# A change to a kernel

A Trainium2 kernel in raw Bass. Each change is traced through the code before it is run; then its result is given, and at the end why.

## The inputs

From the reference program:

~~~python
kernel_name = 'mk_xattn_ffn_d2_seqx_r4_e4d80d'
~~~

The reference program's inputs, by name, type and shape:

~~~text
x: float32 [2, 1024, 256]
ctx_768: float32 [2, 77, 192]
mask_BxS2_bk0: bool [2, 77]
L0_xattn_Wq: float32 [256, 256]
L0_xattn_bq: float32 [256]
L0_xattn_Wk: float32 [192, 256]
L0_xattn_bk: float32 [256]
L0_xattn_Wv: float32 [192, 256]
L0_xattn_bv: float32 [256]
L0_xattn_Wo: float32 [256, 256]
L0_xattn_bo: float32 [256]
L0_ffn_W1: float32 [1024, 256]
L0_ffn_b1: float32 [1024]
L0_ffn_W2: float32 [256, 1024]
L0_ffn_b2: float32 [256]
L1_xattn_ln_x_g: float32 [192]
L1_xattn_ln_x_b: float32 [192]
L1_xattn_ln_l_g: float32 [256]
L1_xattn_ln_l_b: float32 [256]
L1_xattn_qn_g: float32 [64]
L1_xattn_kn_g: float32 [64]
L1_xattn_Wq: float32 [256, 256]
L1_xattn_Wkv: float32 [512, 192]
L1_xattn_Wlkv: float32 [512, 256]
L1_xattn_Wo: float32 [256, 256]
L1_xattn_bo: float32 [256]
L1_ffn_gate_w: float32 [8, 256]
L1_ffn_gate_b: float32 [8]
L1_ffn_w1: float32 [8, 256, 1024]
L1_ffn_b1: float32 [8, 1024]
L1_ffn_w3: float32 [8, 256, 1024]
L1_ffn_b3: float32 [8, 1024]
L1_ffn_w2: float32 [8, 512, 256]
L1_ffn_b2: float32 [8, 256]
L1_ffn_sw1: float32 [256, 1024]
L1_ffn_sb1: float32 [1024]
L1_ffn_sw3: float32 [256, 1024]
L1_ffn_sb3: float32 [1024]
L1_ffn_sw2: float32 [512, 256]
L1_ffn_sb2: float32 [256]
~~~

## The kernel

This version passes the check below. Parts that the changes do not touch are left out, as marked.

~~~python
import concourse.bass as bass
from concourse import mybir
from contextlib import ExitStack
import numpy as np
_INS = ['x', 'ctx_768', 'mask_BxS2_bk0', 'L0_xattn_Wq', 'L0_xattn_bq', 'L0_xattn_Wk', 'L0_xattn_bk', 'L0_xattn_Wv',
        'L0_xattn_bv', 'L0_xattn_Wo', 'L0_xattn_bo', 'L0_ffn_W1', 'L0_ffn_b1', 'L0_ffn_W2', 'L0_ffn_b2',
        'L1_xattn_ln_x_g', 'L1_xattn_ln_x_b', 'L1_xattn_ln_l_g', 'L1_xattn_ln_l_b', 'L1_xattn_qn_g', 'L1_xattn_kn_g',
        'L1_xattn_Wq', 'L1_xattn_Wkv', 'L1_xattn_Wlkv', 'L1_xattn_Wo', 'L1_xattn_bo', 'L1_ffn_gate_w', 'L1_ffn_gate_b',
        'L1_ffn_w1', 'L1_ffn_b1', 'L1_ffn_w3', 'L1_ffn_b3', 'L1_ffn_w2', 'L1_ffn_b2', 'L1_ffn_sw1', 'L1_ffn_sb1',
        'L1_ffn_sw3', 'L1_ffn_sb3', 'L1_ffn_sw2', 'L1_ffn_sb2']
class Chain:
    def __init__(self, eng, sem):
        self.eng, self.sem, self.base, self.n, self.at, self.per = eng, sem, 0, 0, None, 0
    def loop(self, at, per):
        self.at, self.per, self.n = at, per, 0
# ... lines 16 to 27 left out
def program(nc, ins, out):
    f32, bf16, i32, f32r = mybir.dt.float32, mybir.dt.bfloat16, mybir.dt.int32, mybir.dt.float32r
    ALU, ACT, AX = mybir.AluOpType, mybir.ActivationFunctionType, mybir.AxisListType
    P = 128
    B, S, D = ins['x'].shape
    SK, DC = ins['ctx_768'].shape[1:]
    T = B * S // P
    TB = S // P
    KC = D // P
    SKB = B * SK
    HID = ins['L0_ffn_W1'].shape[0]
    HC = HID // P
    DH = ins['L1_xattn_qn_g'].shape[0]
    NH = D // DH
# ... lines 42 to 44 left out
    I = I2 // 2
# ... lines 46 to 51 left out
    LN_EPS, RMS_EPS, QB, QEPS = 1e-5, 1e-8, 127.0, 1e-5
    MAGIC = 12582912.0
# ... lines 54 to 60 left out
    NB = 2 * I2 + D
    ctx = ExitStack()
    with ctx:
        ctx.enter_context(nc.allow_non_contiguous_dma(reason="short bias columns"))
        def sb(name, shape, dt=f32):
            return ctx.enter_context(nc.sbuf_tensor(name, shape, dt))
        def sem(name):
            return ctx.enter_context(nc.semaphore(name))
# ... lines 69 to 75 left out
        early.enter_context(nc.sbuf_tensor("early_rest", [P, SHARED_AT * WEXP - SPLIT], f32))
        split = lambda name: [early.enter_context(nc.sbuf_tensor(f"{name}{u}", [P, KW], f32r)) for u in range(B)]
        q_hi = split("q_hi")
        q_lo = split("q_lo")
        k_hl = split("k_hl")
# ... lines 81 to 84 left out
        small = sb("small", [P, 800])
# ... lines 86 to 105 left out
        h_f = [scr.take(HID) for _ in range(2)]
        h_q = [scr.take(HID, dt=bf16) for _ in range(2)]
# ... lines 108 to 115 left out
        first = scr.at
# ... lines 117 to 144 left out
        xn = ax.take(4 * D, 4)
        xnT = ax.take(KC * 512, KC)
        xq = [ax.take(D, dt=bf16) for _ in range(2)]
# ... lines 148 to 164 left out
        bias_f = aux[:, 0:NB]
# ... lines 166 to 168 left out
        ones_b = sb("ones_b", [P, P], bf16)
        before = sb("before", [P, P], bf16)
        bias_b = sb("bias_b", [96, NB], bf16)
# ... lines 172 to 175 left out
        root_a, root_s, root_t, rstd = (sm.take(T * 2 * NH + 2 * NH) for _ in range(4))
# ... lines 177 to 183 left out
        qg, kg = cols[:, 14:15], cols[:, 15:16]
        wsum, wsc, winv = cols[:, 16:18], cols[:, 18:20], cols[:, 20:22]
        amax, aden, arow = cols[:, 22:24], cols[:, 24:26], cols[:, 26:28]
        hmax, hden, hrow = cols[:, 28:30], cols[:, 30:32], cols[:, 32:34]
        yden = cols[:, 34:36]
        maskc_u = sb("maskc_u", [SK, B], i32)
        mask_row = sb("mask_row", [1, SKB], bf16)
        mask_col = sb("mask_col", [SK, B])
        mx4, sums4 = sm.take(4), sm.take(4)
        mx8 = sm.take(TB)
        negm = sm.take(TB)
        p0T = xnT[:, 0, :]
        banks = ctx.enter_context(nc.psum_tensor("banks", [P, 8 * 512], f32))
        pb = [banks[:, n * 512:(n + 1) * 512] for n in range(8)]
# ... lines 198 to 213 left out
        hot = sb("hot", [96, SLOTS], bf16)
        eno_i = sb("eno_i", [P, 1], i32)
        eno, eno_sh = sb("eno", [P, 1]), sb("eno_sh", [P, 1])
        names = """ld_x ld_l0 ld_ffn ld_l1 ld_route ld_shared ld_e0 ld_mid ld_late ld_last const prep_full prep_free ctx_n w_abs
# ... lines 218 to 224 stand in the diff
            zero xdram scat
            """.split()
        s = {n: sem(n) for n in names}
        st_in = [sem(f"ym_in{u}") for u in range(2)]
# ... lines 229 to 235 left out
        NLD = {}
# ... lines 237 to 241 left out
        def _(sp):
            def load(dst, src, to):
                sp.dma_start(dst, src).then_inc(s[to], 16)
                NLD[to] = NLD.get(to, 0) + 16
            load(l0_wq[:], W['L0_xattn_Wq'].rearrange("(c p) n -> p c n", p=P), 'ld_l0')
            load(ctx_sb[0:SK], W['ctx_768'].rearrange("b k c -> k b c"), 'ld_l0')
            for dst, w in ((l0_wk, 'L0_xattn_Wk'), (l0_wv, 'L0_xattn_Wv')):
                load(dst[:, 0, :], W[w][0:P, :], 'ld_l0')
                load(dst[0:DCR, 1, :], W[w][P:DC, :], 'ld_l0')
            load(l0_wo[:], W['L0_xattn_Wo'].rearrange("(c p) n -> p c n", p=P), 'ld_l0')
            for dst, w in ((bk0, 'L0_xattn_bk'), (bv0, 'L0_xattn_bv'), (bq0, 'L0_xattn_bq')):
                load(dst, W[w].rearrange("(c p) -> p c", p=P), 'ld_l0')
# ... lines 254 to 259 left out
            for dst, w in ((lg, 'L1_xattn_ln_l_g'), (lb, 'L1_xattn_ln_l_b')):
                load(dst, W[w].rearrange("(c p) -> p c", p=P), 'ld_l1')
            for dst, w in ((xg, 'L1_xattn_ln_x_g'), (xb, 'L1_xattn_ln_x_b')):
                load(dst[:, 0:1], W[w][0:P].rearrange("(p a) -> p a", a=1), 'ld_l1')
                load(dst[0:DCR, 1:2], W[w][P:DC].rearrange("(p a) -> p a", a=1), 'ld_l1')
            for dst, w in ((qg, 'L1_xattn_qn_g'), (kg, 'L1_xattn_kn_g')):
                for r in range(0, P, DH):
                    load(dst[r:r + DH], W[w].rearrange("(p a) -> p a", a=1), 'ld_l1')
# ... lines 268 to 305 left out
            sp.wait_ge(s['r_bias'], 1)
            def tiles(k, n, src, dst):
                def turn(t, u, first):
                    if not first:
                        sp.wait_ge(m[k]['xinT_full'], t - 1)
                    sp.dma_start(x_in[u], src[bass.ds(t * P, P), :]).then_inc(m_x[k][u], 16)
                def store(t, u):
# ... lines 313 to 315 left out
                    sp.dma_start(dst[bass.ds(t * P, P), :], y_sb[u]).then_inc(m_st[k][u], 16)
                turn(0, 0, True)
                turn(1, 1, True)
                with sp.Fori(0, (n - 2) // 2) as i:
# ... lines 320 to 340 left out
        def _(pool):
# ... lines 342 to 345 left out
            g.memset(ones_b[:], 1.0)
# ... lines 347 to 350 left out
            link(g.affine_select(out=before[:], in_=ones_b[:], compare_op=ALU.is_gt, fill=0.0, base=0,
                                 pattern=[[1, P]], channel_multiplier=-1))
            link(g.memset(mv[:], 1.0))
            link(g.memset(ctxT[:], 0.0))
            link(g.memset(woT[:], 0.0))
# ... lines 356 to 366 stand in the diff
                                x_sb[:, bass.ds(t, 1), :].rearrange("p a d -> p (a d)"),
                                bo1_all[:], ALU.add).then_inc(s['l_bo'], 1)
            pool.wait_ge(s['l_bo'], T)
            pool.wait_ge(s['l_free'], 1)
            g.memset(bias_f, 0.0).then_inc(s['r_zero'], 1)
            for u in range(2):
                link(g.memset(k_hl[u][:, S + SK:KW].bitcast(f32), 0.0))
                link(g.memset(k_hi[u][DH:DA, 0:S + SK].bitcast(f32), 1.0))
                link(g.memset(vh[u][:, :, DH:DA], 1.0))
            def head(n, h, b):
                if n is not None:
                    pool.wait_ge(s['a_o'], n - 1)
                pool.wait_ge(s['a_hi'], 5 if n is None and b == 0 else 10 if n is None else n * 5 + 5)
                col = h * DH + 2 * D
                g.tensor_copy(vh[b][:, 0:TB, 0:DH], qkv[:, b * TB:(b + 1) * TB, bass.ds(col, DH)])
                g.tensor_copy(vh[b][0:SK, TB, 0:DH], ckv[0:SK, b, bass.ds(h * DH + D, DH)]).then_inc(s['a_v'], 1)
# ... lines 383 to 399 stand in the diff
                                 pattern=[[1, E], [-1, E]], channel_multiplier=0))
            g.iota(slot_no[:], pattern=[[1, SLOTS]], base=0, channel_multiplier=0,
                   allow_small_or_imprecise_dtypes=True).then_inc(s['r_table'], 1)
            pool.wait_ge(s['zero'], 16 * SLOTS)
            for t in range(T):
                pool.wait_ge(s['r_x'], t + 1)
                g.tensor_copy(xm[:, t, :], xn[:, t % 4, :]).then_inc(s['r_xm'], 1)
            def folded(dst, src):
                n = E // 2
                while n > 1:
                    link(g.tensor_tensor(src[:, :, 0:n], src[:, :, 0:n], src[:, :, n:2 * n], ALU.add))
                    n //= 2
                link(g.tensor_tensor(dst.unsqueeze(2), src[:, :, 0:1], src[:, :, 1:2], ALU.add))
            pool.wait_ge(s['r_start'], 1)
            link(g.tensor_tensor(row[:], pos[:, 0:T, :], tstart.unsqueeze(1).to_broadcast([P, T, E]), ALU.add))
# ... lines 415 to 424 left out
            def routed(e):
                at = e * WEXP
                for off, w, c in ((OFF1, W['L1_ffn_w1'], KC), (OFF3, W['L1_ffn_w3'], KC), (OFF2, W['L1_ffn_w2'], IC)):
                    n = w.shape[-1]
# ... lines 429 to 435 left out
            def pick(dst, t, sem):
                g.tensor_copy(dst[0:96, :], hot[:, bass.ds(t, 1)].to_broadcast([96, P])).then_inc(m[1][sem], 1)
# ... lines 438 to 463 left out
        def _(pe):
            mm = nc.tensor.matmul
# ... lines 466 to 475 left out
            pe.wait_ge(s['ld_l0'], NLD['ld_l0'])
# ... lines 477 to 509 left out
            def turn_w1(kc):
                pe.wait_ge(s['f_pre'], 1)
# ... lines 512 to 515 left out
            def turn_w2(half):
                pe.wait_ge(s['f_pre'], 2)
# ... lines 518 to 523 left out
            def turn_wq():
                pe.wait_ge(s['ld_l1'], NLD['ld_l1'])
# ... lines 526 to 566 left out
            def weights_sums():
                pe.wait_ge(s['w_abs'], 1)
                mm(pb[2][:, 510:512], ones[:], wsum, start=True, stop=True).then_inc(s['w_sum'], 1)
# ... lines 570 to 610 left out
            def ffn_in(t, u, first):
                pe.wait_ge(s['f_xq'], t + 1)
# ... lines 613 to 615 left out
                last.then_inc(s['f_xqT_full'], 1)
                pe.wait_ge(s['f_xqT'], t + 1)
                if not first:
                    pe.wait_ge(s['f_acc'], t - 1)
# ... lines 620 to 623 left out
                last.then_inc(s['f_h'], 1)
            def ffn_out(t, u):
                pe.wait_ge(s['f_hq'], t + 1)
# ... lines 627 to 629 left out
                last.then_inc(s['f_hqT_full'], 1)
                pe.wait_ge(s['f_hqT'], t + 1)
                pe.wait_ge(s['f_yout'], t)
                for hc in range(HC):
                    last = mm(pb[6][:, 0:D], h_qT[u][:, hc, :], w2T[:, hc, :], start=hc == 0, stop=hc == HC - 1)
                last.then_inc(s['f_y'], 1)
# ... lines 636 to 638 left out
            with pe.Fori(0, (T - 2) // 2) as i:
# ... lines 640 to 643 left out
            def proj_in(t, u):
                pe.wait_ge(s['l_xh'], t + 1)
                pe.wait_ge(s['l_xT'], t)
                for kc in range(KC):
                    last = tr(pb[0][:, kc * P:(kc + 1) * P], xn[:, u, kc * P:(kc + 1) * P], ident[:])
                last.then_inc(s['l_xT_full'], 1)
            def proj(t, u, first):
                pe.wait_ge(s['l_xT'], t + 1)
                if not first:
                    pe.wait_ge(s['l_qk'], t - 1)
                    pe.wait_ge(s['l_v'], t - 1)
                for o, a, n in ((pb[1 + 2 * u], 0, 2 * D), (pb[2 + 2 * u], 2 * D, D)):
                    for kc in range(KC):
                        last = mm(o[:, 0:n], xnT[:, kc, u * P:(u + 1) * P], wT[:, kc, a:a + n], start=kc == 0, stop=kc == KC - 1)
# ... lines 658 to 663 left out
            with pe.Fori(0, (T - 4) // 2) as i:
# ... lines 665 to 670 left out
            TP = pb[7]
            KTILES = [(c * P, P) for c in range(TB)] + [(S, SK)]
            NU = 2 * len(KTILES)
            flat = lambda v: v.rearrange("p a b -> p (a b)")
# ... lines 675 to 684 stand in the diff
                        last = tr(TP[:, j * P:(j + 1) * P], src[:, (k % 2) * 4 + j, :], ident[:])
# ... lines 686 to 699 stand in the diff
                    pe.wait_ge(s['a_negm'], n + 1)
                claim(use + half)
                for j in range(4):
                    last = mm(TP[DH:DA, j * P:(j + 1) * P], negm[:, half * 4 + j:half * 4 + j + 1], ident[:], start=True, stop=True)
                last.then_inc(s['t_full'], 1)
            def scores(n, b, q):
                c, half = divmod(q, 2)
                a, w = KTILES[c]
                if q >= 2 or not isinstance(n, int) or n > 0:
                    pe.wait_ge(s['a_p'], n * NU + (q - 1))
                cols = slice(half * 512, (half + 1) * 512)
                mm(pb[3 + q % 2][0:w, :], k_hl[b][:, a:a + w], q_hi[b][:, cols], start=True, stop=False)
                mm(pb[3 + q % 2][0:w, :], k_hi[b][0:DA, a:a + w], q_lo[b][0:DA, cols], start=False, stop=True)\
                    .then_inc(s['a_s_full'], 1)
            def values(n, b, q):
# ... lines 715 to 717 left out
                mm(pb[5 + half][0:DA, :], vh[b][0:w, c, :], pT[q % 3][0:w, :], start=c == 0,
                   stop=c == len(KTILES) - 1).then_inc(s['a_pv'], 1)
            def joined(n, h, use, b, t):
                if t == 0:
                    pe.wait_ge(s['a_o'], n + 1)
                claim(use + t)
                mm(TP[:, 0:D + 1], oT[b][0:DA, t * P:(t + 1) * P], flat(woT[0:DA, bass.ds(h, 1), :]), start=True, stop=True)\
                    .then_inc(s['t_full'], 1)
            def step(n, b, h_last, use, first, last):
                pe.wait_ge(s['t_free'], use)
                pe.wait_ge(s['a_khi'], n + 1)
                pe.wait_ge(s['a_v'], n + 1)
                out_at = use if last else use + 5
                minus_at = use + 5 if first else use + 5 + TB
                scores(n, b, 0)
                for q in range(NU):
                    if q + 1 < NU:
                        scores(n, b, q + 1)
                    if q == 0 and not first:
                        pe.wait_ge(s['a_o'], n)
                    values(n, b, q)
                    if q < 5 and not last:
                        turned(n + 1, use, 1 - b, q)
                    if 5 <= q < 5 + TB:
                        if not last:
                            maxima(n + 1, use, 1 - b, q - 5)
                        if not first:
                            joined(n - 1, h_last, out_at, 1 - b, q - 5)
                    if q in (15, 16) and not last:
                        minus(n + 1, minus_at, q - 15)
# ... lines 748 to 757 stand in the diff
            with pe.Fori(0, NH - 1) as i:
                step(i * 2 + 1, 1, i, i * (2 * USES) + (USES - 1), False, False)
                step(i * 2 + 2, 0, i, i * (2 * USES) + (2 * USES - 1), False, False)
            end = (HEADS - 1) * USES - 1
            step(HEADS - 1, 1, NH - 1, end, False, True)
            for t in range(TB):
                joined(HEADS - 1, NH - 1, end + TB, 1, t)
            GATES, PLACES = slice(0, T * E), T * E
            with pe.Fori(0, T // 4) as i:
                for u in range(4):
                    t = i * 4 + u
                    pe.wait_ge(s['r_x'], t + 1)
                    for kc in range(KC):
                        last = tr(pb[u][:, kc * P:(kc + 1) * P], xn[:, u, kc * P:(kc + 1) * P], ident[:])
                    last.then_inc(s['r_xT_full'], 1)
                for u in range(4):
                    t = i * 4 + u
                    pe.wait_ge(s['r_xT'], t + 1)
                    for kc in range(KC):
                        last = mm(pb[7][:, bass.ds(t * E, E)], xnT[:, kc, u * P:(u + 1) * P], gateT[:, kc, :],
                                  start=kc == 0, stop=kc == KC - 1)
                    last.then_inc(s['r_logit'], 1)
            def places():
                pe.wait_ge(s['r_sel'], 1)
                o = pb[7][:, PLACES:PLACES + (T + 1) * E]
                mm(o[:, 0:T * E], before[:], flat(sel_b), start=True, stop=False)
                mm(o[:, T * E:], ones_b[:], sel_b[:, 0, :], start=False, stop=False)
                for t in range(T):
                    n = T - max(t, 1)
                    later = o[:, (t + 1) * E:(t + 1 + n) * E].rearrange("p (a b) -> p a b", a=n)
                    last = mm(later, ones_b[:], sel_b[:, t:t + 1, :].to_broadcast([P, n, E]), start=False, stop=t == T - 1)
                last.then_inc(s['r_pos_full'], 1)
            def mixture(k, n, where, hot_of, split, between):
# ... lines 791 to 809 left out
                def second(t, u, at):
# ... lines 811 to 816 left out
                    mm(pb[6][:, 0:D], hot_of(u)[1], bias_b[:, 2 * I2:NB], start=False, stop=True).then_inc(m[k]['y'], 1)
                def step(t, u, turn, at_before, at, more):
                    first = at_before is None
# ... lines 820 to 848 left out
            pe.wait_ge(s['ld_shared'], NLD['ld_shared'])
            pe.wait_ge(s['r_bias'], 1)
            pe.wait_ge(s['r_hot_sh'], 1)
            mixture(0, T, lambda t: SHARED_AT * WEXP, lambda u: (hot_sh[:], hot_sh[:]), PLACES_AT, places)
            pe.wait_ge(s['ld_e0'], NLD['ld_e0'])
            pe.wait_ge(s['ld_mid'], NLD['ld_mid'])
# ... lines 855 to 859 left out
            mixture(1, SLOTS, slot_at, lambda u: (hot_t[u][0:96, :], hot_y[u][0:96, :]), (OTHERS - 1) // 2,
                    lambda: pe.wait_ge(s['ld_last'], NLD['ld_last']))
        @block.scalar
        def _(act):
# ... lines 864 to 908 left out
            def tokens0(it):
                act.wait_ge(s['g_xnT_full'], it + 1)
                a(xnT[:, 0, :], pb[0][:], ACT.Copy)
                a(xnT[:, 1, :], pb[1][:], ACT.Copy).then_inc(s['g_xnT'], 1)
            tokens0(0)
            for it in range(T // 4):
# ... lines 915 to 917 left out
                a(flat(p0), flat(p0), ACT.Exp, scale=SCALE0).then_inc(s['g_p'], 1)
# ... lines 919 to 921 left out
            def ffn_T(t, u):
                act.wait_ge(s['f_xqT_full'], t + 1)
                a(xqT[u][:].rearrange("p a b -> p (a b)"), pb[7][:].bitcast(bf16)[:, 0:D], ACT.Copy).then_inc(s['f_xqT'], 1)
            def ffn_act(t, u):
                act.wait_ge(s['f_acc'], t + 1)
                a(h_f[u], h_f[u], ACT.Gelu).then_inc(s['f_amax'], 1)
            def ffn_quant(t, u):
                act.wait_ge(s['f_hqT_full'], t + 1)
                a(h_qT[u][:].rearrange("p a b -> p (a b)"), pb[4 + u][:].bitcast(bf16), ACT.Copy).then_inc(s['f_hqT'], 1)
            ffn_T(0, 0)
            with act.Fori(0, (T - 2) // 2) as i:
# ... lines 933 to 943 left out
            def proj_T(t, u, first):
                act.wait_ge(s['l_xT_full'], t + 1)
                if not first:
                    act.wait_ge(s['l_qkv'], t - 1)
                for kc in range(KC):
                    last = a(xnT[:, kc, u * P:(u + 1) * P], pb[0][:, kc * P:(kc + 1) * P], ACT.Identity,
                             scale=lg[:, kc:kc + 1], bias=lb[:, kc:kc + 1])
                last.then_inc(s['l_xT'], 1)
            def proj_qk(t, u):
                act.wait_ge(s['l_qkv'], t + 1)
                act.wait_ge(s['const'], 2)
                a(qkv[:, bass.ds(t, 1), 0:2 * D].rearrange("p a d -> p (a d)"), pb[1 + 2 * u][:], ACT.Copy)\
# ... lines 956 to 958 left out
            with act.Fori(0, (T - 2) // 2) as i:
                for u in range(2):
                    proj_qk(i * 2 + u, u)
                    proj_T(i * 2 + (2 + u), u, False)
            proj_qk(T - 2, 0)
            proj_qk(T - 1, 1)
# ... lines 965 to 976 stand in the diff
            def step(n, b, use, first, last):
                minus_at = use + 5 if first else use + 5 + TB
                for q in range(NU):
                    act.wait_ge(s['a_s_full'], n * NU + (q + 1))
                    if q >= 3 or not first:
                        act.wait_ge(s['a_pv'], n * NU + (q - 2))
                    if q < 2 * TB:
# ... lines 984 to 986 left out
                    if 1 <= q <= 5 and not last:
                        high(n + 1, use, 1 - b, q - 1)
                    if q in (16, 17) and not last:
                        minus(minus_at, 1 - b, q - 16)
                act.wait_ge(s['a_pv'], n * NU + NU)
# ... lines 992 to 998 stand in the diff
            with act.Fori(0, NH - 1) as i:
                step(i * 2 + 1, 1, i * (2 * USES) + (USES - 1), False, False)
                step(i * 2 + 2, 0, i * (2 * USES) + (2 * USES - 1), False, False)
            step(HEADS - 1, 1, (HEADS - 1) * USES - 1, False, True)
            root(T)
            with act.Fori(0, T // 4) as i:
                for u in range(4):
# ... lines 1006 to 1008 left out
                    a(xnT[:, :, u * P:(u + 1) * P], pb[u][:, 0:D].rearrange("p (a b) -> p a b", a=KC), ACT.Copy).then_inc(s['r_xT'], 1)
            act.wait_ge(s['r_e'], 1)
            a(score[:], score[:], ACT.Exp).then_inc(s['r_exp'], 1)
            def mixture(k, n):
                def tokens(t, u):
                    act.wait_ge(m[k]['xinT_full'], t + 1)
                    a(x_inT[u][:].rearrange("p a b -> p (a b)"), pb[4][:, 0:D], ACT.Copy).then_inc(m[k]['xinT'], 1)
                def lifted(t, side):
                    act.wait_ge(m[k]['prod'], t * 2 + (1 + side))
                    act.wait_ge(m[k]['lined' if side else 'gated'], t)
                    a(lift[side], pb[2 * side + 1][:], ACT.Copy).then_inc(m[k]['lifted'], 1)
                def hidden(t):
                    act.wait_ge(m[k]['hT_full'], t + 1)
                    a(h_moeT[:].rearrange("p a b -> p (a b)"), pb[5][:], ACT.Copy).then_inc(m[k]['hT'], 1)
                def result(t, u, turn):
                    act.wait_ge(m_st[k][u], turn * 16)
                    act.wait_ge(m[k]['y'], t + 1)
                    a(y_sb[u], pb[6][:, 0:D], ACT.Copy).then_inc(m[k]['ysb'], 1)
                def step(t, u, turn, first, more):
                    lifted(t, 0)
                    if not first:
                        hidden(t - 1)
                    act.wait_ge(m[k]['gated'], t + 1)
                    a(sig, gate, ACT.Sigmoid, scale=ALPHA).then_inc(m[k]['sigd'], 1)
                    lifted(t, 1)
                    if more:
                        tokens(t + 1, 1 - u)
                    if not first and k == 1:
                        result(t - 1, 1 - u, turn)
                tokens(0, 0)
# ... lines 1039 to 1051 left out
        def _(ve):
# ... lines 1053 to 1070 left out
            ve.wait_ge(s['ld_x'], NLD['ld_x'])
# ... lines 1072 to 1079 left out
            ve.wait_ge(s['ld_l0'], NLD['ld_l0'])
# ... lines 1081 to 1083 left out
            v.tensor_scalar(root_a[:, 0:T + B], mv[:, :, 1], LN_EPS, None, ALU.add).then_inc(s['root_in'], 1)
# ... lines 1085 to 1102 left out
            def magnitudes():
# ... lines 1104 to 1107 left out
                ve.wait_ge(s['ld_ffn'], NLD['ld_ffn'])
                v.tensor_reduce(wsum[:, 0:1], w1_raw[:], AX.XY, ALU.add, apply_absolute_value=True)
                v.tensor_reduce(wsum[:, 1:2], w2_raw[:], AX.XY, ALU.add, apply_absolute_value=True).then_inc(s['w_abs'], 1)
            def ternary(k):
# ... lines 1112 to 1116 left out
                link(v.tensor_scalar(raw[:], raw[:], winv[:, k:k + 1], MAGIC, ALU.mult, ALU.add))
                link(v.tensor_scalar(raw[:], raw[:], MAGIC, 1.0, ALU.subtract, ALU.min))
                v.tensor_scalar(q, raw[:], -1.0, None, ALU.max).then_inc(s['f_pre'], 1)
            def masks():
                ve.wait_ge(s['ld_l1'], NLD['ld_l1'])
                v.tensor_scalar(mask_row[:], mask_u[0:1, :], BIG, -BIG, ALU.mult, ALU.add)
                link(v.tensor_scalar(mask_col[:], maskc_u[:], BIG, -BIG, ALU.mult, ALU.add))
# ... lines 1124 to 1126 left out
            for it in range(T // 4):
                ve.wait_ge(s['g_sc'], it + 1)
                sc = pb[2][:, 0:4 * SK].rearrange("p (a b) -> p a b", a=4)
                link(v.tensor_reduce(mx4, sc, AX.X, ALU.max))
                v.tensor_tensor(p0[:], sc, mx4.unsqueeze(2).to_broadcast([P, 4, SK]), ALU.subtract).then_inc(s['g_sh'], 1)
# ... lines 1132 to 1134 left out
                link(v.tensor_reduce(sums4, p0[:], AX.X, ALU.add))
# ... lines 1136 to 1140 left out
                for u in range(4):
                    t = it * 4 + u
                    last = v.scalar_tensor_tensor(x_sb[:, t, :], pb[4 + u // 2][:, (u % 2) * D:(u % 2 + 1) * D],
                                                  sums4[:, u:u + 1], x_sb[:, t, :], ALU.mult, ALU.add)
                link(last)
                for u in range(4):
                    t = it * 4 + u
                    last = v.bn_stats(stats[:, t, :], x_sb[:, t, :])
                link(last)
# ... lines 1150 to 1166 stand in the diff
                last.then_inc(s['f_acc'], 1)
            def ffn_requantise(t, u):
                ve.wait_ge(s['f_amax'], t + 1)
                link(v.tensor_reduce(hmax[:, u:u + 1], h_f[u], AX.X, ALU.max, apply_absolute_value=True))
# ... lines 1171 to 1179 stand in the diff
                v.scalar_tensor_tensor(tile(t), pb[6][:, 0:D], hden[:, u:u + 1], tile(t), ALU.mult, ALU.add)\
# ... lines 1181 to 1199 stand in the diff
            aggregate()
            link(v.tensor_scalar(root_a[:, 0:T], mv[:, 0:T, 1], LN_EPS, None, ALU.add))
            v.tensor_copy(root_t[:, 0:1], root_a[:, 0:1]).then_inc(s['root_in'], 1)
            norm(T, 0.0)
# ... lines 1204 to 1207 left out
            v.tensor_scalar(root_a[:, 0:T], root_t[:, 0:T], LN_EPS, None, ALU.add).then_inc(s['root_in'], 1)
# ... lines 1209 to 1211 left out
            def proj_tokens(t, u):
                normalise(xn[:, u, :], t).then_inc(s['l_xh'], 1)
            def proj_kept(t, u):
# ... lines 1215 to 1219 left out
                v.tensor_reduce(ss_l[:, bass.ds(t * (2 * NH), 2 * NH)], sq[u].rearrange("p (a b) -> p a b", a=2 * NH), AX.X, ALU.add)
            ss_l = p0[:].rearrange("p a b -> p (a b)")
            NSS = T * 2 * NH + 2 * NH
            link(v.memset(ss_l[:, 0:NSS], 1.0))
            ve.wait_ge(s['prep_free'], NLD['prep'])
            for b in range(B):
                link(v.tensor_tensor(sq[b][0:SK, 0:D], ckv[0:SK, b, 0:D], ckv[0:SK, b, 0:D], ALU.mult))
                v.tensor_reduce(ss_l[0:SK, T * 2 * NH + b * NH:T * 2 * NH + (b + 1) * NH],
                                sq[b][0:SK, 0:D].rearrange("p (a b) -> p a b", a=NH), AX.X, ALU.add)
            proj_tokens(0, 0)
            proj_tokens(1, 1)
            with ve.Fori(0, (T - 2) // 2) as i:
                link.loop(i, 2)
# ... lines 1233 to 1241 left out
            v.tensor_scalar(root_a[:, 0:NSS], ss_l[:, 0:NSS], 1.0 / DH, None, ALU.mult).then_inc(s['root_in'], 1)
            norm(NSS, RMS_EPS)
            rq = rstd[:, 0:T * 2 * NH].rearrange("p (a b) -> p a b", a=T)
            link(v.tensor_scalar(rq[:, :, 0:NH], rq[:, :, 0:NH], float(DH) ** -0.5, None, ALU.mult))
            HEADS, USES = B * NH, 5 + TB + 2
            ve.wait_ge(s['l_bo'], T)
            def scaled(h, b):
                for dst, a0, r0 in ((q_dup, 0, 0), (k_dup[:, 0:TB, :], D, NH)):
                    src = qkv[:, b * TB:(b + 1) * TB, bass.ds(h * DH + a0, DH)].unsqueeze(2).to_broadcast([P, TB, 2, DH])
                    r = rq[:, b * TB:(b + 1) * TB, bass.ds(h + r0, 1)].unsqueeze(2).to_broadcast([P, TB, 2, DH])
                    v.tensor_tensor(dst.rearrange("p t (a d) -> p t a d", a=2), src, r, ALU.mult)
                rc = rstd[0:SK, bass.ds(h + (b * NH + T * 2 * NH), 1)]
# ... lines 1254 to 1271 stand in the diff
            def joined(use, b, t):
                ve.wait_ge(s['t_full'], use + (t + 1))
                link(v.reciprocal(yden[:, 0:1], pb[7][:, D:D + 1]))
                x_t = x_sb[:, b * TB + t, :]
                v.scalar_tensor_tensor(x_t, pb[7][:, 0:D], yden[:, 0:1], x_t, ALU.mult, ALU.add).then_inc(s['t_free'], 1)
            def step(n, b, use, h_next, first, last, more):
                if not last:
                    for k in range(5):
                        low(n + 1, 1 - b, k)
                for t in range(TB):
                    if not last:
                        maximum(n + 1, t)
                    if not first:
                        joined(use if last else use + 5, 1 - b, t)
                if not last:
                    minus(n + 1)
                if more:
# ... lines 1289 to 1300 stand in the diff
                step(i * 2 + 1, 1, i * (2 * USES) + (USES - 1), i + 1, False, False, True)
                step(i * 2 + 2, 0, i * (2 * USES) + (2 * USES - 1), i + 2, False, False, True)
            link.done(NH - 2)
            end = (HEADS - 3) * USES - 1
            step(HEADS - 3, 1, end, NH - 1, False, False, True)
# ... lines 1306 to 1308 left out
            for t in range(TB):
                joined(end + TB, 1, t)
            ve.wait_ge(s['t_free'], end + 2 * TB)
            v.tensor_copy(mx4[:, 0:1], yden[:, 0:1]).then_inc(s['a_oT'], 1)
            ve.wait_ge(s['a_oT'], 1)
            with ve.Fori(0, T) as t:
                link.loop(t, 1)
                link(statistics(t))
            link.done(T)
# ... lines 1318 to 1323 stand in the diff
                    ve.wait_ge(s['r_xT_full'], i * 4)
                    normalise(xn[:, u, :], i * 4 + u).then_inc(s['r_x'], 1)
            wide = lambda ap: ap.unsqueeze(2).to_broadcast([P, T, E])
            ve.wait_ge(s['r_logit'], T)
            lg3 = pb[7][:, 0:T * E].rearrange("p (a b) -> p a b", a=T)
            link(v.tensor_reduce(den16, lg3, AX.X, ALU.max))
            v.tensor_tensor(score[:], lg3, wide(den16), ALU.subtract).then_inc(s['r_e'], 1)
            ve.wait_ge(s['r_exp'], 1)
            link(v.tensor_reduce(den16, score[:], AX.X, ALU.add))
            link(v.reciprocal(den16, den16))
            link(v.tensor_tensor(score[:], score[:], wide(den16), ALU.mult))
            link(v.tensor_tensor(biased[:], score[:], gateb[:].unsqueeze(1).to_broadcast([P, T, E]), ALU.add))
# ... lines 1336 to 1343 left out
            link(v.tensor_tensor(bg1, bg1, bg2, ALU.add))
            link(v.tensor_reduce(rank[:], bg1, AX.X, ALU.add))
# ... lines 1346 to 1348 left out
            def places():
                ve.wait_ge(s['r_pos_full'], 1)
                link(v.tensor_copy(flat(pos[:]), pb[7][:, T * E:(2 * T + 1) * E]))
                link(v.tensor_scalar(ntile, pos[:, T, :], 1.0 / P, 0.5 - 0.5 / P, ALU.mult, ALU.add))
                link(v.tensor_scalar(ntile_r, ntile, MAGIC, None, ALU.add))
                link(v.tensor_scalar(ntile, ntile_r, MAGIC, None, ALU.subtract))
                link(v.tensor_tensor_scan(tend, ones[:, 0:E], ntile, 0.0, ALU.mult, ALU.add))
                link(v.tensor_tensor(tstart, tend, ntile, ALU.subtract))
# ... lines 1357 to 1360 left out
                link(v.tensor_reduce(slot_e[:], slot_cmp[:], AX.X, ALU.add))
# ... lines 1362 to 1364 left out
            def mixture(k, n, split, between):
                def step(t):
# ... lines 1367 to 1376 left out
                    v.scalar_tensor_tensor(h_moe, line, 1.0, sig, ALU.add, ALU.mult).then_inc(m[k]['hid'], 1)
                def result(t):
                    ve.wait_ge(m[k]['y'], t + 1)
                    v.tensor_tensor(tile(t), tile(t), pb[6][:, 0:D], ALU.add).then_inc(m[k]['ysb'], 1)
# ... lines 1381 to 1415 left out
~~~

## The check

Each version is built for the chip and then run in the instruction-level simulator with its race detector on. The run must end, and the outputs must be finite and agree with the reference within bounds. A version can fail by a data race, a semaphore race, a deadlock, NaN or inf, wrong values, a read of memory that it has not written, or a refusal by the build. The simulator fills memory that was never written with NaN and refuses most reads of bytes that still belong to an earlier tile.

## Change 1, to the kernel above

~~~diff
--- before.py
+++ after.py
@@ -218,7 +218,7 @@
             w_sum
             root_in root_out chain chain_pool
             g_xn g_xnT_full g_xnT g_sc g_sh g_p g_pT_full g_pT g_av
-            f_xq f_xqT_full f_xqT f_acc f_pre f_h f_amax f_h127 f_hq f_hqT_full f_hqT f_y f_yout f_b2
+            f_xm f_hm f_xq f_xqT_full f_xqT f_acc f_pre f_h f_amax f_h127 f_hq f_hqT_full f_hqT f_y f_yout f_b2
             l_free l_xh l_xT_full l_xT l_qkv l_qk l_v l_sq l_ss l_bo
             a_qk a_v a_hi a_khi t_full t_free a_mx_full a_mx_free a_negm a_s_full a_p a_pv a_o a_oT
             r_x r_xm r_xT_full r_xT r_logit r_e r_exp r_sel r_pos_full r_pos r_slot r_zero r_bias r_hot_sh r_table r_start
@@ -356,11 +356,27 @@
             link(g.memset(woT[DH:DA, :, D:D + 1], 1.0))
             g.iota(eno_i[:], pattern=[[0, 1]], base=0, channel_multiplier=1).then_inc(s['const'], 1)
             flat = lambda v: v.rearrange("p a b -> p (a b)")
-            with pool.Fori(0, T) as t:
-                pool.wait_ge(s['f_xq'], t + 1)
+            def tokens(t, u, first):
+                pool.wait_ge(s['f_xm'], t + 1)
+                if not first:
+                    pool.wait_ge(s['f_xqT_full'], t - 1)
+                g.tensor_scalar(xq[u][:], xn[:, u, :], MAGIC, QB, ALU.subtract, ALU.min).then_inc(s['f_xq'], 1)
                 g.tensor_tensor(x_sb[:, bass.ds(t, 1), :].rearrange("p a d -> p (a d)"),
                                 x_sb[:, bass.ds(t, 1), :].rearrange("p a d -> p (a d)"),
                                 b2_all[:], ALU.add).then_inc(s['f_b2'], 1)
+            def hidden(t, u, first):
+                pool.wait_ge(s['f_hm'], t + 1)
+                if not first:
+                    pool.wait_ge(s['f_hqT_full'], t - 1)
+                g.tensor_scalar(h_q[u], h_f[u], MAGIC, QB, ALU.subtract, ALU.min).then_inc(s['f_hq'], 1)
+            tokens(0, 0, True)
+            tokens(1, 1, True)
+            hidden(0, 0, True)
+            with pool.Fori(0, (T - 2) // 2) as i:
+                for u in range(2):
+                    tokens(i * 2 + (2 + u), u, False)
+                    hidden(i * 2 + (1 + u), 1 - u, False)
+            hidden(T - 1, 1, False)
             with pool.Fori(0, T) as t:
                 pool.wait_ge(s['l_xh'], t + 1)
                 g.tensor_tensor(x_sb[:, bass.ds(t, 1), :].rearrange("p a d -> p (a d)"),
@@ -383,17 +399,19 @@
                 g.tensor_copy(k_hi[b][0:DH, 0:S + SK], k_hl[b][0:DH, 0:S + SK]).then_inc(s['a_khi'], 1)
             head(None, 0, 0)
             head(None, 0, 1)
-            pool.wait_ge(s['ld_route'], NLD['ld_route'])
+            PARTS = 3
             part = bias_part[0:96, :]
-            for k in range(3):
-                link(g.tensor_copy(part, bias_f[0:96, :]))
-                link(g.tensor_copy(bias_b[32 * k:32 * k + 32, :], part[32 * k:32 * k + 32, :]))
-                if k < 2:
-                    link(g.tensor_tensor(bias_f[0:96, :], bias_f[0:96, :], part, ALU.subtract))
-            pool.sem_inc(s['r_bias'], 1)
-            with pool.Fori(0, NH - 1) as i:
+            for i in range(NH - 1):
                 for b in range(B):
                     head(i * 2 + (2 + b), i + 1, b)
+                for k in range(PARTS)[i::NH - 1]:
+                    if k == 0:
+                        pool.wait_ge(s['ld_route'], NLD['ld_route'])
+                    link(g.tensor_copy(part, bias_f[0:96, :]))
+                    link(g.tensor_copy(bias_b[32 * k:32 * k + 32, :], part[32 * k:32 * k + 32, :]))
+                    if k < PARTS - 1:
+                        link(g.tensor_tensor(bias_f[0:96, :], bias_f[0:96, :], part, ALU.subtract))
+            pool.sem_inc(s['r_bias'], 1)
             pool.wait_ge(s['a_oT'], 1)
             link(g.memset(lower[:], 1.0))
             link(g.affine_select(out=lower[:], in_=lower[:], compare_op=ALU.is_gt, fill=0.0, base=0,
@@ -675,10 +693,11 @@
             def claim(use):
                 if not isinstance(use, int) or use > 0:
                     pe.wait_ge(s['t_free'], use)
-            def turned(n, use, b, k):
+            def turned(n, use, b, k, TP=TP):
                 if k == 0:
                     pe.wait_ge(s['a_qk'], n + 1)
-                claim(use + k)
+                if TP is pb[7]:
+                    claim(use + k)
                 if k < 4:
                     src = q_dup if k < 2 else k_dup
                     for j in range(4):
@@ -686,14 +705,14 @@
                 else:
                     last = tr(TP[:, 0:SK], k_dup[0:SK, TB, :], ident[0:SK, 0:SK])
                 last.then_inc(s['t_full'], 1)
-            def maxima(n, use, b, t):
+            def maxima(n, use, b, t, o=0, ahead=0):
                 if t == 0:
                     pe.wait_ge(s['t_free'], use + 5)
-                if t > 0 or not isinstance(n, int) or n > 0:
-                    pe.wait_ge(s['a_mx_free'], n * TB + t)
+                if t > ahead or not isinstance(n, int) or n > 0:
+                    pe.wait_ge(s['a_mx_free'], n * TB + (t - ahead))
                 for a, w in ((0, 512), (512, 512), (S, SK + SK % 2)):
-                    mm(banks[:, a:a + w], q_hi[b][:, t * P:(t + 1) * P], k_hl[b][:, a:a + w], start=True, stop=a < S)
-                mm(banks[:, S:S + SK], ones_b[0:1, :], mask_row[0:1, b * SK:(b + 1) * SK], start=False, stop=True)\
+                    mm(banks[:, o + a:o + a + w], q_hi[b][:, t * P:(t + 1) * P], k_hl[b][:, a:a + w], start=True, stop=a < S)
+                mm(banks[:, o + S:o + S + SK], ones_b[0:1, :], mask_row[0:1, b * SK:(b + 1) * SK], start=False, stop=True)\
                     .then_inc(s['a_mx_full'], 1)
             def minus(n, use, half):
                 if half == 0:
@@ -748,10 +767,10 @@
             HEADS = B * NH
             USES = 5 + TB + 2
             for k in range(5):
-                turned(0, 0, 0, k)
+                turned(0, 0, 0, k, pb[3 + k])
             pe.wait_ge(s['a_v'], 1)
             for t in range(TB):
-                maxima(0, 0, 0, t)
+                maxima(0, 0, 0, t, t % 2 * 3 * 512, 1)
             for half in range(2):
                 minus(0, 5, half)
             step(0, 0, 0, 7, True, False)
@@ -965,12 +984,12 @@
             root(T * 2 * NH + 2 * NH)
             NU = 2 * (TB + 1)
             HEADS, USES = B * NH, 5 + TB + 2
-            def high(n, use, b, k):
+            def high(n, use, b, k, o=pb[7]):
                 act.wait_ge(s['t_full'], use + (k + 1))
                 act.wait_ge(s['const'], 2)
                 dst, gam = ((q_hi[b][:, (k % 2) * 512:(k % 2 + 1) * 512], qg) if k < 2 else
                             (k_hl[b][:, (k - 2) * 512:min((k - 1) * 512, S + SK)], kg))
-                a(dst, pb[7][:, 0:dst.shape[-1]], ACT.Copy, scale=gam[:, :]).then_inc(s['a_hi'], 1)
+                a(dst, o[:, 0:dst.shape[-1]], ACT.Copy, scale=gam[:, :]).then_inc(s['a_hi'], 1)
             def minus(use, b, half):
                 act.wait_ge(s['t_full'], use + (half + 1))
                 a(q_lo[b][DH:DA, half * 512:(half + 1) * 512], pb[7][DH:DA, :], ACT.Copy).then_inc(s['t_free'], 1)
@@ -992,7 +1011,7 @@
                 a(oT[b][0:DA, 0:512], pb[5][0:DA, :], ACT.Copy)
                 a(oT[b][0:DA, 512:S], pb[6][0:DA, :], ACT.Copy).then_inc(s['a_o'], 1)
             for k in range(5):
-                high(0, 0, 0, k)
+                high(0, 0, 0, k, pb[3 + k])
             for half in range(2):
                 minus(5, 0, half)
             step(0, 0, 7, True, False)
@@ -1150,17 +1169,20 @@
             aggregate()
             v.tensor_scalar(root_a[:, 0:T], mv[:, 0:T, 1], LN_EPS, None, ALU.add).then_inc(s['root_in'], 1)
             norm(T, 0.0)
-            def ffn_quantise(t, u):
+            def ffn_quantise(t, u, first):
+                if not first:
+                    ve.wait_ge(s['f_xq'], t - 1)
                 link(normalise(xn[:, u, :], t))
                 link(v.tensor_reduce(amax[:, u:u + 1], xn[:, u, :], AX.X, ALU.max, apply_absolute_value=True))
                 link(v.tensor_scalar(aden[:, u:u + 1], amax[:, u:u + 1], QEPS, None, ALU.max))
                 link(v.reciprocal(arow[:, u:u + 1], aden[:, u:u + 1]))
                 link(v.tensor_scalar(arow[:, u:u + 1], arow[:, u:u + 1], QB, None, ALU.mult))
-                link(v.tensor_scalar(xn[:, u, :], xn[:, u, :], arow[:, u:u + 1], MAGIC, ALU.mult, ALU.add))
                 v.tensor_scalar(aden[:, u:u + 1], aden[:, u:u + 1], wsc[:, 0:1], 1.0 / QB, ALU.mult, ALU.mult)
-                v.tensor_scalar(xq[u][:], xn[:, u, :], MAGIC, QB, ALU.subtract, ALU.min).then_inc(s['f_xq'], 1)
-            def ffn_hidden(t, u):
+                v.tensor_scalar(xn[:, u, :], xn[:, u, :], arow[:, u:u + 1], MAGIC, ALU.mult, ALU.add).then_inc(s['f_xm'], 1)
+            def ffn_hidden(t, u, first):
                 ve.wait_ge(s['f_h'], t + 1)
+                if not first:
+                    ve.wait_ge(s['f_hq'], t - 1)
                 for half in range(2):
                     c = slice(half * 512, (half + 1) * 512)
                     last = v.scalar_tensor_tensor(h_f[u][:, c], pb[2 * u + half][:], aden[:, u:u + 1], b1_all[:, c], ALU.mult, ALU.add)
@@ -1171,9 +1193,8 @@
                 link(v.tensor_scalar(hden[:, u:u + 1], hmax[:, u:u + 1], QEPS, None, ALU.max))
                 link(v.reciprocal(hrow[:, u:u + 1], hden[:, u:u + 1]))
                 link(v.tensor_scalar(hrow[:, u:u + 1], hrow[:, u:u + 1], QB, None, ALU.mult))
-                link(v.tensor_scalar(h_f[u], h_f[u], hrow[:, u:u + 1], MAGIC, ALU.mult, ALU.add))
                 v.tensor_scalar(hden[:, u:u + 1], hden[:, u:u + 1], wsc[:, 1:2], 1.0 / QB, ALU.mult, ALU.mult)
-                v.tensor_scalar(h_q[u], h_f[u], MAGIC, QB, ALU.subtract, ALU.min).then_inc(s['f_hq'], 1)
+                v.tensor_scalar(h_f[u], h_f[u], hrow[:, u:u + 1], MAGIC, ALU.mult, ALU.add).then_inc(s['f_hm'], 1)
             def ffn_finish(t, u):
                 ve.wait_ge(s['f_y'], t + 1)
                 ve.wait_ge(s['f_b2'], t + 1)
@@ -1181,19 +1202,19 @@
                     .then_inc(s['f_yout'], 1)
                 ve.wait_ge(s['f_yout'], t + 1)
                 link(statistics(t))
-            ffn_quantise(0, 0)
-            ffn_quantise(1, 1)
-            ffn_hidden(0, 0)
+            ffn_quantise(0, 0, True)
+            ffn_quantise(1, 1, True)
+            ffn_hidden(0, 0, True)
             ffn_requantise(0, 0)
             with ve.Fori(0, (T - 2) // 2) as i:
-                link.loop(i, 24)
+                link.loop(i, 20)
                 for u in range(2):
-                    ffn_quantise(i * 2 + (2 + u), u)
-                    ffn_hidden(i * 2 + (1 + u), 1 - u)
+                    ffn_quantise(i * 2 + (2 + u), u, False)
+                    ffn_hidden(i * 2 + (1 + u), 1 - u, False)
                     ffn_finish(i * 2 + u, u)
                     ffn_requantise(i * 2 + (1 + u), 1 - u)
             link.done((T - 2) // 2)
-            ffn_hidden(T - 1, 1)
+            ffn_hidden(T - 1, 1, False)
             ffn_finish(T - 2, 0)
             ffn_requantise(T - 1, 1)
             ffn_finish(T - 1, 1)
@@ -1254,18 +1275,18 @@
                 csrc = ckv[0:SK, b, bass.ds(h * DH, DH)].unsqueeze(1).to_broadcast([SK, 2, DH])
                 v.tensor_scalar(k_dup[0:SK, TB, :].rearrange("p (a d) -> p a d", a=2), csrc, rc, None, ALU.mult)\
                     .then_inc(s['a_qk'], 1)
-            def low(n, b, k):
+            def low(n, b, k, o=pb[7]):
                 ve.wait_ge(s['a_hi'], n * 5 + (k + 1))
                 if k < 2:
-                    hi, dst, src, gam = q_hi[b][0:DH], q_lo[b][0:DH], pb[7][0:DH], qg[0:DH, :]
+                    hi, dst, src, gam = q_hi[b][0:DH], q_lo[b][0:DH], o[0:DH], qg[0:DH, :]
                 else:
-                    hi, dst, src, gam = k_hl[b][DH:P], k_hl[b][DH:P], pb[7][DH:P], kg[DH:P, :]
+                    hi, dst, src, gam = k_hl[b][DH:P], k_hl[b][DH:P], o[DH:P], kg[DH:P, :]
                 at = slice((k % 2) * 512, (k % 2 + 1) * 512) if k < 4 else slice(S, S + SK)
                 v.scalar_tensor_tensor(dst[:, at], src[:, 0:at.stop - at.start], gam, hi[:, at].bitcast(f32), ALU.mult, ALU.subtract)\
                     .then_inc(s['t_free'], 1)
-            def maximum(n, t):
+            def maximum(n, t, o=0):
                 ve.wait_ge(s['a_mx_full'], n * TB + (t + 1))
-                v.tensor_reduce(mx8[:, t:t + 1], banks[:, 0:S + SK], AX.X, ALU.max).then_inc(s['a_mx_free'], 1)
+                v.tensor_reduce(mx8[:, t:t + 1], banks[:, o:o + S + SK], AX.X, ALU.max).then_inc(s['a_mx_free'], 1)
             def minus(n):
                 ve.wait_ge(s['a_mx_free'], n * TB + TB)
                 v.tensor_scalar(negm, mx8, -1.0, None, ALU.mult).then_inc(s['a_negm'], 1)
@@ -1289,12 +1310,11 @@
                     scaled(h_next, b)
             scaled(0, 0)
             for k in range(5):
-                low(0, 0, k)
-            ve.wait_ge(s['t_free'], 5)
+                low(0, 0, k, pb[3 + k])
+            for t in range(TB):
+                maximum(0, t, t % 2 * 3 * 512)
+            minus(0)
             scaled(0, 1)
-            for t in range(TB):
-                maximum(0, t)
-            minus(0)
             step(0, 0, 7, 1, True, False, True)
             with ve.Fori(0, NH - 2) as i:
                 link.loop(i, 2 * TB)
@@ -1318,6 +1338,7 @@
             aggregate()
             v.tensor_scalar(root_a[:, 0:T], mv[:, 0:T, 1], LN_EPS, None, ALU.add).then_inc(s['root_in'], 1)
             norm(T, 0.0)
+            ve.wait_ge(s['r_bias'], 1)
             with ve.Fori(0, T // 4) as i:
                 for u in range(4):
                     ve.wait_ge(s['r_xm'], i * 4)
~~~

### Trace

1. The hunks in order.
   - Names: `f_xm` and `f_hm` are added.
   - Pool FFN: `tokens` writes `xq[u]` from `xn[:, u, :]` and adds `b2_all`; `hidden` writes `h_q[u]` from `h_f[u]`.
   - Pool heads: the loop is unrolled in Python, the three bias parts go between heads, and `r_bias` comes after them.
   - PE: `turned` takes a bank and claims only for `pb[7]`; `maxima` takes an offset and `ahead`; head 0 uses banks 3 to 7, then 0-2 and 3-5 alternately.
   - ACT: `high` takes a bank.
   - Vector FFN: the quantising writes are gone, there are new waits, and `link.loop` goes from 24 to 20.
   - Vector attention: `low` and `maximum` take a place, `scaled(0, 1)` moves after `minus(0)`, and the `t_free` wait is removed.
   - Vector: a wait on `r_bias` is added before `xn` is rewritten.

2. Shapes. q and k fill `pb[1]` with 2*D = 512 columns, so D = 256. q_dup duplicates each head to 128 columns, so DH = 64, NH = 4 and HEADS = 8. S is 1024 by the halves of 512, TB = 8, B = 2, T = 16.

3. Is the chain count 20 right? `ffn_quantise` links normalise, reduce, max, reciprocal and scale: 5. `ffn_requantise` links 4, `ffn_finish` 1, and `ffn_hidden` none in what is printed. That gives 10 per u and 20 per trip. The old code gives 6 + 5 + 1 = 12 per u, 24 per trip, which agrees with the old constant.

4. Are the vector reads after the reordering covered? The `xn` multiply reads `arow`, whose last write is linked before it, and the unlinked `aden` write touches other bytes. `aden` is read in `ffn_hidden` after `f_h`, which follows `f_xq`, then `f_xm`, whose increment sits on a vector instruction later than the `aden` write. The old code had `f_xq` in that position. `hden` stands likewise behind `f_hm` and `f_y`.

5. WAR on `xn` and `xq`. For t = 2, vector waits `f_xq` >= 1, so Pool has read tile 0 from `xn[:, 0, :]`. Pool waits `f_xm` >= 3 and `f_xqT_full` >= 1, so PE has transposed tile 0 from `xq[0]`. A middle t = 9 gives 8 and 8, covering tile 7. Last, t = 15 gives 14 and 14, covering tile 13. Each wait matches a buffer distance of two.

6. WAR on `h_f` and `h_q`. Vector `ffn_hidden(1, 1, False)` waits `f_hq` >= 0, which is right since buffer 1 is unused. For t = 2 it waits >= 1, so tile 0 is read. The epilogue t = 15 waits 14. Pool waits `f_hqT_full` >= t - 1 before writing `h_q[u]`. ACT's Gelu touches `h_f` only between `f_acc` and `f_amax`, ahead of `f_hm`.

7. Does Pool's addition to `x_sb` precede normalise's read? `f_xm` is on an instruction issued after the link on normalise, so that read is complete. `ffn_finish` still waits `f_b2` >= t + 1.

8. Can the FFN deadlock? Pool runs tokens 0, 1, hidden 0, tokens 2, hidden 1, tokens 3, hidden 2. Vector runs q0, q1, h0, rq0, q2, h1, finish0, rq1, q3, h2, finish1, rq2.
   - Tokens 2 needs q2, which needs `f_xq` 1, already given.
   - finish0 needs `f_y` 1, from Pool hidden 0 and rq0, and `f_b2` 1.
   - Tokens 3 needs q3, after rq1. h2 needs `f_h` 3, thus tokens 2, already issued. finish1 needs `f_hq` 2, Pool hidden 1, ahead of tokens 3.
   - The end is h15, finish14, rq15, then Pool hidden 15, then finish15.

   PE's loop order (lines 636 to 643) is left out; its printed waits are satisfied when `ffn_in(t + 1)` precedes `ffn_out(t)`.

9. Reuse after the FFN. `proj_tokens(0, 0)` rewrites `xn`. `ffn_finish(T - 1)` waits `f_b2` >= 16, on a Pool instruction behind the last `xq` write, and `f_y` 16 implies `f_xq` 16 and `f_hq` 16 through PE. Covered.

10. Operand legality. Pool's `tensor_scalar` has fp32 SBUF input, two immediates and bf16 SBUF output, and no PSUM. The Trainium skill's GPSIMD page bars PSUM, and each core works on its own partitions, so no cross-core read arises.

11. Banks in head 0. `turned(0, 0, 0, k, pb[3 + k])`: k = 0..3 go to banks 3 to 6 unclaimed. k = 4 passes the same `pb[7]` object, so `claim(4)` waits `t_free` >= 4. Four lows supply that without needing k = 4, so there is no cycle. `high(k)` waits `t_full` k + 1 and `low(k)` waits `a_hi` k + 1, so the two readers of one bank are ordered.

12. Who last used banks 3 to 6? `proj_qk` on ACT read bank 3, and bank 4's V reader is in left-out lines. PE waits `a_qk` >= 1, raised by vector after `norm(NSS, RMS_EPS)`, whose root comes from ACT after its `proj_qk` calls. Either possible reader engine is behind that. Bank 6 was read before `f_yout`, by vector, and bank 5 before `f_hqT`, which PE waited on. No gap appears.

13. Alternating maxima. t = 0 waits `t_free` >= 5: all lows done, banks 3 to 7 free. It writes banks 0-2; t = 1 writes 1536 onwards, banks 3-5, with no further wait. t = 2 waits `a_mx_free` >= 1 (maximum 0 done), t = 3 waits 2, t = 7 waits 6. `maximum(0, t, t % 2 * 3 * 512)` reads the same offsets. The PSUM page calls for ordering by bank, and the simultaneous sets are disjoint.

14. Do head 0's scores collide with maximum 7 in banks 3-5? `scores(0, 0, 0)` has no `a_p` wait. PE has passed `minus(0, 5, 0)`, which waits `a_negm` >= 1, and vector's `minus` waits `a_mx_free` >= 8. Maximum 7 is finished. `maxima(1)` starts with a wait of 8.

15. Removed `ve.wait_ge(s['t_free'], 5)`. `scaled(0, 1)` overwrites `q_dup` and `k_dup`, read by PE in `turned(0)`. `low(0, 0, 4)` waits `a_hi` >= 5, which needs `t_full` 5. PE wants `a_qk` 2 only inside `step(0)`, and vector reaches it after `minus(0)` without needing that step.

16. Bias parts. `range(3)[i::3]` gives k = 0, 1, 2 for i = 0, 1, 2; `ld_route` is waited at k = 0 before `bias_f` is read. Integer arguments to `head` give waits `a_o` 1..6 and `a_hi` 15..40 for n = 2..7, unchanged. Every copy is linked before `sem_inc`.

17. Does later bias work meet a reuse of `aux`? `bias_f` is `aux[:, 0:NB]`, where `xn` may lie. Vector now waits `r_bias` before normalise writes `xn`; ACT's `xnT` writes follow `r_x`. SP waits `r_bias` before mixture transfers. The place of `bias_part` (lines 117 to 144) and SP's loads in lines 268 to 305 are left out. Pool reaches `r_bias` needing only `a_o` 6 and `a_hi` 40, so vector's wait cannot cycle.

18. Weighing. No printed line yields a race, cycle or value change: the arithmetic is the same, moved to Pool. The riskiest new access is the unclaimed use of banks 3 to 5 by head 0 followed by `scores`, closed by `pe.wait_ge(s['a_negm'], n + 1)`. What remains is the unseen placement of `bias_part`. The forecast is a pass.

Verdict before the run: it passes the check (chance of passing: 87 in 100).

### Result

The version passed the check.

## Why change 1 passed

A near version failed with a data race:

~~~text
RaceCondition: Single-core race (core 0)
READ(small) without proper synchronization with prior op WRITE(small) which is DVE instruction #412, but this READ is only synchronized with DVE instructions through #411.
Prior Instruction I-4738 : DVE TensorScalarPtr out=[dt.float32@small_set+706:[[800, 128], [1, 1]]] in=[dt.float32@small_set+706:[[800, 128], [1, 1]], dt.float32@small_set+695:[[800, 128], [1, 1]], 0.007874015748031496] op0=AluOpType.mult reverse0=False op1=AluOpType.mult reverse1=False apply_transpose=False is_tensor_scalar_addr=False is_scalar_tensor_tensor=False is_tensor_tensor_scan=False negate_second_output=False 
[cut]
~~~

From that version to this one:

~~~diff
--- before.py
+++ after.py
@@ -1178,6 +1178,6 @@
                 link(v.reciprocal(arow[:, u:u + 1], aden[:, u:u + 1]))
                 link(v.tensor_scalar(arow[:, u:u + 1], arow[:, u:u + 1], QB, None, ALU.mult))
+                v.tensor_scalar(aden[:, u:u + 1], aden[:, u:u + 1], wsc[:, 0:1], 1.0 / QB, ALU.mult, ALU.mult)
                 v.tensor_scalar(xn[:, u, :], xn[:, u, :], arow[:, u:u + 1], MAGIC, ALU.mult, ALU.add).then_inc(s['f_xm'], 1)
-                v.tensor_scalar(aden[:, u:u + 1], aden[:, u:u + 1], wsc[:, 0:1], 1.0 / QB, ALU.mult, ALU.mult)
             def ffn_hidden(t, u, first):
                 ve.wait_ge(s['f_h'], t + 1)
@@ -1194,6 +1194,6 @@
                 link(v.reciprocal(hrow[:, u:u + 1], hden[:, u:u + 1]))
                 link(v.tensor_scalar(hrow[:, u:u + 1], hrow[:, u:u + 1], QB, None, ALU.mult))
+                v.tensor_scalar(hden[:, u:u + 1], hden[:, u:u + 1], wsc[:, 1:2], 1.0 / QB, ALU.mult, ALU.mult)
                 v.tensor_scalar(h_f[u], h_f[u], hrow[:, u:u + 1], MAGIC, ALU.mult, ALU.add).then_inc(s['f_hm'], 1)
-                v.tensor_scalar(hden[:, u:u + 1], hden[:, u:u + 1], wsc[:, 1:2], 1.0 / QB, ALU.mult, ALU.mult)
             def ffn_finish(t, u):
                 ve.wait_ge(s['f_y'], t + 1)
@@ -1339,4 +1339,5 @@
             v.tensor_scalar(root_a[:, 0:T], mv[:, 0:T, 1], LN_EPS, None, ALU.add).then_inc(s['root_in'], 1)
             norm(T, 0.0)
+            ve.wait_ge(s['r_bias'], 1)
             with ve.Fori(0, T // 4) as i:
                 for u in range(4):
~~~

The easiest place to break is the pair of last writes in `ffn_requantise`: the scaling of `hden` comes first, and `v.tensor_scalar(h_f[u], h_f[u], hrow[:, u:u + 1], MAGIC, ALU.mult, ALU.add).then_inc(s['f_hm'], 1)` comes last. The increment therefore stands behind the `hden` write. `f_hm` leads through Pool's `f_hq` and PE's `f_y` to `ffn_finish`, which reads `hden[:, u:u + 1]`.

The near version wrote `hden` after that increment. Its message names a write of `small` at column 706 with a scalar at 695 and the factor 1/127. The distance of 11 fits `hden[:, 0:1]` (column 30 of `cols`) against `wsc[:, 1:2]` (column 19). The read was synchronised only through #411, likely the `h_f` write, while the `hden` write was #412.

The reader is cut. It is likely `ffn_finish(T - 2, 0)`: between `ffn_requantise(14, 0)` and it, only `ffn_hidden(T - 1, 1, ...)` runs, with no `link`. Inside the loop, the links of the next `ffn_quantise` cover the write.

The deciding rule comes from the message: a wait covers the producing engine only through the instruction that carries the increment, even for a reader on the same engine. The Vector engine page likewise says that the DRAIN does not make a same-engine read after a write safe.

The trace in hindsight. The forecast was right. Step 4 decided it: "`hden` stands likewise behind `f_hm` and `f_y`", which holds because the increment is on the later instruction. Step 18 ranks head 0's banks as the riskiest access, whereas the near run broke at `hden`. Step 17 is false in "needing only `a_o` 6 and `a_hi` 40": at `k == 0` Pool also waits `pool.wait_ge(s['ld_route'], NLD['ld_route'])`, and the lines that raise it are left out. Steps 8, 12 and 17 rested partly on left-out lines: PE's loop order, bank 4's reader, and the placing of `bias_part` with SP's loads. The pass settles for the simulator that no cycle or race arises from these; it settles nothing for the chip.

To carry over. When a semaphore increment moves to another instruction, or the last writes of a helper are reordered, check that every value its waiters read, on the same engine too, is written at or before the incrementing instruction. Check the epilogue separately, where the loop's intervening waits are missing.
